# A change to a kernel

A Trainium2 kernel in raw Bass. Each change is traced through the code before it is run; then its result is given, and at the end why.

## The reference

~~~python
import numpy as np
import jax
import jax.numpy as jnp
def _softmax(x, axis=-1):
    return jax.nn.softmax(x, axis=axis)
def _gelu(x):
    return jax.nn.gelu(x, approximate=True)
def _silu(x):
    return jax.nn.silu(x)
def _sigmoid(x):
    return jax.nn.sigmoid(x)
def _layernorm(x, axis=-1, eps=1e-05):
    m = jnp.mean(x, axis=axis, keepdims=True)
    v = jnp.var(x, axis=axis, keepdims=True)
    return (x - m) / jnp.sqrt(v + eps)
def _scatter_add(tgt, idx, src, axis=0):
    return tgt.at[idx].add(src)
def _segment_sum(src, seg, n):
    return jax.ops.segment_sum(src, seg, n)
kernel_name = 'mk_gps_d1_gnn_r16_dc8996'
def setup_inputs(seed: int=0):
    np.random.seed(seed)
    _w = jnp.asarray
    def _rec_inputs():
        import jax
        import jax.numpy as jnp
        _gk = jax.random.key(seed)
        x = -0.0002117 + 1 * jax.random.normal(jax.random.fold_in(_gk, 1), (6250, 256), jnp.float32)
        src = jax.random.randint(jax.random.fold_in(_gk, 2), (100000,), 0, 6250, jnp.int32)
        dst = jax.random.randint(jax.random.fold_in(_gk, 3), (100000,), 0, 6250, jnp.int32)
        _o = jnp.argsort(dst, stable=True)
        src = src[_o]
        dst = dst[_o]
        edge_weight = jax.random.uniform(jax.random.fold_in(_gk, 12), (100000,), jnp.float32, 0.0, 1)
        return (x, src, dst, edge_weight)
    x, src, dst, edge_weight = _rec_inputs()
    def _L0_gnn_setup():
        import jax, jax.numpy as jnp
        import numpy as np
        N_NODES = 6250
        N_EDGES = 200000
        D_IN = 256
        D_OUT = 256
        key = jax.random.key(seed)
        k1, k2, k3, k4, k5, k6 = jax.random.split(key, 6)
        x = jax.random.normal(k1, (N_NODES, D_IN), dtype=jnp.float32)
        edge_row = jax.random.randint(k2, (N_EDGES,), 0, N_NODES, dtype=jnp.int32)
        edge_col = jax.random.randint(k3, (N_EDGES,), 0, N_NODES, dtype=jnp.int32)
        edge_val = jax.random.uniform(k4, (N_EDGES,), dtype=jnp.float32)
        bound = 1.0 / np.sqrt(D_IN)
        W = jax.random.uniform(k5, (D_OUT, D_IN), minval=-bound, maxval=bound, dtype=jnp.float32)
        b = jax.random.uniform(k6, (D_OUT,), minval=-bound, maxval=bound, dtype=jnp.float32)
        return {'x': x, 'edge_row': edge_row, 'edge_col': edge_col, 'edge_val': edge_val, 'W': W, 'b': b}
    _L0_gnn_all = _L0_gnn_setup()
    _L0_gnn_in = {k: v for k, v in _L0_gnn_all.items() if k in ('W', 'b')}
    del _L0_gnn_all
    def _L0_mix_setup():
        import jax, jax.numpy as jnp
        import numpy as np
        NUM_HEADS = 8
        key = jax.random.key(seed)
        ks = jax.random.split(key, 5)
        B, N, C = (8, 1024, 256)
        x = jax.random.normal(ks[0], (B, N, C), dtype=jnp.float32)
        Wq = jax.random.normal(ks[1], (C, C), dtype=jnp.float32) * 0.02
        Wkv = jax.random.normal(ks[2], (2 * C, C), dtype=jnp.float32) * 0.02
        Wproj = jax.random.normal(ks[3], (C, C), dtype=jnp.float32) * 0.02
        bproj = jnp.zeros((C,), dtype=jnp.float32)
        return {'x': x, 'Wq': Wq, 'Wkv': Wkv, 'Wproj': Wproj, 'bproj': bproj}
    _L0_mix_all = _L0_mix_setup()
    _L0_mix_in = {k: v for k, v in _L0_mix_all.items() if k in ('Wq', 'Wkv', 'Wproj', 'bproj')}
    del _L0_mix_all
    def _L0_ffn_setup():
        import jax, jax.numpy as jnp
        import numpy as np
        B, S, D, H, E, K = (8, 512, 256, 1024, 8, 2)
        key = jax.random.key(seed)
        ks = jax.random.split(key, 7)
        s_in = 1.0 / np.sqrt(D)
        s_hid = 1.0 / np.sqrt(H)
        return {'x': jax.random.normal(ks[0], (B, S, D), dtype=jnp.float32), 'Wg': jax.random.uniform(ks[1], (E, D), jnp.float32, -s_in, s_in), 'bg': jax.random.uniform(ks[2], (E,), jnp.float32, -s_in, s_in), 'W1': jax.random.uniform(ks[3], (E, H, D), jnp.float32, -s_in, s_in), 'b1': jax.random.uniform(ks[4], (E, H), jnp.float32, -s_in, s_in), 'W2': jax.random.uniform(ks[5], (E, D, H), jnp.float32, -s_hid, s_hid), 'b2': jax.random.uniform(ks[6], (E, D), jnp.float32, -s_hid, s_hid)}
    _L0_ffn_all = _L0_ffn_setup()
    _L0_ffn_in = {k: v for k, v in _L0_ffn_all.items() if k in ('Wg', 'bg', 'W1', 'b1', 'W2', 'b2')}
    del _L0_ffn_all
    return {'x': x, 'src': src, 'dst': dst, 'edge_weight': edge_weight, 'L0_gnn_W': _L0_gnn_in['W'], 'L0_gnn_b': _L0_gnn_in['b'], 'L0_mix_Wq': _L0_mix_in['Wq'], 'L0_mix_Wkv': _L0_mix_in['Wkv'], 'L0_mix_Wproj': _L0_mix_in['Wproj'], 'L0_mix_bproj': _L0_mix_in['bproj'], 'L0_ffn_Wg': _L0_ffn_in['Wg'], 'L0_ffn_bg': _L0_ffn_in['bg'], 'L0_ffn_W1': _L0_ffn_in['W1'], 'L0_ffn_b1': _L0_ffn_in['b1'], 'L0_ffn_W2': _L0_ffn_in['W2'], 'L0_ffn_b2': _L0_ffn_in['b2']}
def reference(x, src, dst, edge_weight, L0_gnn_W, L0_gnn_b, L0_mix_Wq, L0_mix_Wkv, L0_mix_Wproj, L0_mix_bproj, L0_ffn_Wg, L0_ffn_bg, L0_ffn_W1, L0_ffn_b1, L0_ffn_W2, L0_ffn_b2):
    import jax
    import jax.numpy as jnp
    def _L0_gnn_ref(x, edge_row, edge_col, edge_val, W, b):
        import jax, jax.numpy as jnp
        import numpy as np
        N_NODES = 6250
        N_EDGES = 200000
        D_IN = 256
        D_OUT = 256
        gathered = edge_val[:, None] * x[edge_col]
        agg = jax.ops.segment_sum(gathered, edge_row, num_segments=N_NODES)
        return jnp.einsum('nd,od->no', agg, W) + b
    def _L0_mix_ref(x, Wq, Wkv, Wproj, bproj):
        import jax, jax.numpy as jnp
        import numpy as np
        NUM_HEADS = 8
        B, N, C = x.shape
        h = NUM_HEADS
        d = C // h
        q = jnp.einsum('bnc,oc->bno', x, Wq).reshape(B, N, h, d).transpose(0, 2, 1, 3)
        kv = jnp.einsum('bnc,oc->bno', x, Wkv).reshape(B, N, 2, h, d)
        k = kv[:, :, 0].transpose(0, 2, 1, 3)
        v = kv[:, :, 1].transpose(0, 2, 1, 3)
        q = jax.nn.elu(q) + 1.0
        k = jax.nn.elu(k) + 1.0
        k_sum = k.sum(axis=2)
        D_inv = 1.0 / jnp.maximum(jnp.einsum('bhnd,bhd->bhn', q, k_sum), 1e-06)
        context = jnp.einsum('bhnd,bhne->bhde', k, v)
        attn = jnp.einsum('bhnd,bhde->bhne', q, context) * D_inv[..., None]
        out = attn.transpose(0, 2, 1, 3).reshape(B, N, C)
        out = jnp.einsum('bnc,oc->bno', out, Wproj) + bproj
        return out
    def _L0_ffn_ref(x, Wg, bg, W1, b1, W2, b2):
        import jax, jax.numpy as jnp
        import numpy as np
        B, S, D, H, E, K = (8, 512, 256, 1024, 8, 2)
        gate_scores = jnp.einsum('bsd,ed->bse', x, Wg) + bg
        topk_scores, topk_idx = jax.lax.top_k(gate_scores, K)
        topk_probs = jax.nn.softmax(topk_scores, axis=-1)
        combine = jnp.sum(topk_probs[..., None] * jax.nn.one_hot(topk_idx, E, dtype=x.dtype), axis=-2)
        out = jnp.zeros_like(x)
        for e in range(E):
            h = jax.nn.relu(jnp.einsum('bsd,hd->bsh', x, W1[e]) + b1[e])
            y = jnp.einsum('bsh,dh->bsd', h, W2[e]) + b2[e]
            out = out + combine[..., e:e + 1] * y
        return out
    xn = _layernorm(x, axis=-1)
    x = x + _L0_gnn_ref(xn, src, dst, edge_weight, L0_gnn_W, L0_gnn_b) + _L0_mix_ref(xn[None], L0_mix_Wq, L0_mix_Wkv, L0_mix_Wproj, L0_mix_bproj)[0]
    x = x + _L0_ffn_ref(_layernorm(x, axis=-1)[None], L0_ffn_Wg, L0_ffn_bg, L0_ffn_W1, L0_ffn_b1, L0_ffn_W2, L0_ffn_b2)[0]
    return x
_drawn_inputs = setup_inputs
def setup_inputs(seed=0):
    import zlib
    import numpy as np
    out = dict(_drawn_inputs(seed))
    spreads = {'L0_mix_bproj': (0.0, 0.1)}
    factors = {'L0_mix_Wq': 8.0,
     'L0_mix_Wkv': 8.0,
     'L0_mix_Wproj': 8.0,
     'L0_ffn_bg': 2.765,
     'L0_ffn_b1': 8.0,
     'L0_ffn_b2': 7.214}
    for name, (base, spread) in spreads.items():
        noise = np.random.default_rng([zlib.crc32(name.encode()), seed]).standard_normal(out[name].shape)
        drawn = base * np.exp(spread * noise) if base else spread * noise
        out[name] = jnp.asarray(drawn.astype(out[name].dtype))
    for name, factor in factors.items():
        out[name] = (out[name] * factor).astype(out[name].dtype)
    return out
~~~

## The kernel

This version passes the check below. Parts that the changes do not touch are left out, as marked.

~~~python
import numpy as np
import concourse.bass as bass
from concourse import mybir
from contextlib import ExitStack
F32, F16, I32, U32, U16 = (mybir.dt.float32, mybir.dt.float16, mybir.dt.int32, mybir.dt.uint32, mybir.dt.uint16)
ALU = mybir.AluOpType
ACT = mybir.ActivationFunctionType
AX = mybir.AxisListType
P = 128
N, D = 6250, 256
NT = -(-N // P)
TAIL = N - (NT - 1) * P
NP = NT * P
# ... lines 14 to 17 left out
EC = GT * NG
RUN, SC, PC = 8, 32, 4
# ... lines 20 to 22 left out
UG, HG, OG, QG, BG, LEAD = 12, 8, 4, 6, 3, 6
GAIN = 6
ET = -(-ETM // (2 * UG)) * 2 * UG
assert EC > EF and GT * P + NT * (RUN - 1) <= SC * P
NE, H, TOP = 8, 1024, 2
MT = (TOP * N + NE * (P - 1)) // P
HB = H // P
DH = D // P
# ... lines 31 to 33 left out
MISC = 3888
REC = 2440
CH = DH * NE * H // 1024
ROW = 2 * D + 2 * NE
class Arena:
    def __init__(self, t, cols):
        self.t, self.at, self.cols = t, 0, cols
    def take(self, n, dt=F32):
        words = n if dt in (F32, I32, U32) else -(-n // 2)
        words += words % 2
        a = self.t[:, self.at:self.at + words]
        self.at += words
        assert self.at <= self.cols, (self.at, self.cols)
        return (a if dt == F32 else a.bitcast(dt))[:, 0:n]
class Core:
    pass
def part_of(at, n):
    return slice(at, at + n) if isinstance(at, int) else bass.ds(at, n)
def matrix(a, n, m):
    return a.rearrange("p (n m) -> p n m", n=n, m=m)
# ... lines 54 to 57 left out
        self.before = self.n + self.k
# ... lines 59 to 62 left out
    def add(self, ins):
        self.k += 1
        ins.then_inc(self.sem, 1)
    def sync(self):
        self.e.wait_ge(self.sem, self.n + self.k)
    def link(self, ins):
        self.add(ins)
        self.sync()
# ... lines 71 to 76 left out
        c.acc = sb("acc", NT * D)
        c.big = sb("big", 4 * 8192)
        c.rec = sb("rec", REC, I32)
        c.pos = sb("pos", ET, I32)
        c.misc = sb("misc", MISC)
# ... lines 82 to 84 left out
        c.before = k.take(P, F16)
        c.column = k.take(P)
        c.idx = [k.take(UG, I32) for _ in range(2)]
        c.spare = k.take(8)
        c.valid = k.take(1)
# ... lines 90 to 92 left out
        c.scale = k.take(2)
        c.descale = k.take(2)
        ps = ctx.enter_context(nc.psum_tensor("ps", [P, 8 * 512], F32))
        c.bank = [ps[:, 512 * i:512 * i + 512] for i in range(8)]
# ... lines 97 to 117 left out
    def __init__(self, j, u, more=True):
        self.j, self.u, self.i, self.more = j, u, j * 4 + u, more
# ... lines 120 to 131 left out
def rank(nc, c, A):
    big, misc, rec = Arena(c.big, 32768), Arena(c.misc, MISC), Arena(c.rec, REC)
    rec.t = c.rec[:, :].bitcast(F32)
    hots = big.take(NT * EC, F16)
# ... lines 136 to 139 left out
    mask, upto, base = (big.take(EC) for _ in range(3))
# ... lines 141 to 147 left out
    number = big.take(64)
# ... lines 149 to 158 left out
    pieces = ring.take(PC * EC * 2, F16).rearrange("p (k n a) -> p k n a", k=PC, a=2)
# ... lines 160 to 167 left out
    numbers = big.at
# ... lines 169 to 174 left out
    nos.at = numbers
# ... lines 176 to 204 left out
    S = lambda name: c.sem("rank_" + name)
# ... lines 206 to 224 left out
    with nc.Block(no_gpsimd_drain=True) as block:
# ... lines 226 to 259 left out
        def _(e):
            g = Chain(e, s_g)
            iota = lambda t, pattern, base=0, by=0: g.add(e.iota(
                t, pattern=pattern, base=base, channel_multiplier=by, allow_small_or_imprecise_dtypes=True))
            select = lambda out, t, op, base, pattern, by, fill=0.0: e.affine_select(
                out=out, in_=t, compare_op=op, fill=fill, base=base, pattern=pattern, channel_multiplier=by).then_inc(s_k, 1)
            e.wait_ge(s_zero, 1)
            e.iota(zeros.bitcast(F16).rearrange("p (n k) -> p n k", k=PC)[:, :, 0], pattern=[[NP // 4 // P, P]], base=0,
                   channel_multiplier=0, allow_small_or_imprecise_dtypes=True).then_inc(s_spread, 1)
# ... lines 269 to 322 left out
        def _(e):
            v = Chain(e, s_c)
            e.memset(src[:, EF:EC], NP + P).then_inc(s_preset, 1)
# ... lines 326 to 338 left out
            for b in range(NT):
                e.tensor_scalar(onehot[:, b, :], blk16, number[:, b:b + 1], None, ALU.is_equal).then_inc(s_hot, 1)
# ... lines 341 to 405 left out
            def whole(n):
# ... lines 407 to 413 left out
                elif n == 2:
                    e.wait_ge(s_int, 1)
                    e.tensor_scalar(blk_i, dst, 2, None, ALU.logical_shift_right).then_inc(s_int, 1)
                else:
                    e.wait_ge(s_whi, 1)
                    e.scalar_tensor_tensor(out=pieces[:, 3, :, :], in0=twice(wgt.bitcast(F32)), scalar=c.gscale[:, 0:1],
                                           in1=pieces[:, 2, :, :], op0=ALU.mult, op1=ALU.subtract).then_inc(s_wlo, 1)
# ... lines 421 to 440 left out
            def column(s):
                across = lambda a: a.rearrange("p (n a) -> p n a", a=1)
                e.tensor_tensor(col_hot[s.u % 2], one(col_no).to_broadcast([P, GT, SC]),
                                across(col16[:, part_of(s.i * GT, GT)]).to_broadcast([P, GT, SC]), ALU.is_equal).then_inc(s_col, 1)
            def hot(s):
# ... lines 446 to 449 left out
                e.tensor_tensor(slot_hot[u], slot_no, one(slot16[:, edges]).to_broadcast([P, P, GT]), ALU.is_equal).then_inc(s_hots, 1)
                e.wait_ge(s_mask, s.i + 1)
                e.tensor_tensor(prod32[u], masks[u].bitcast(I32).rearrange("p (n k c) -> p n k c", n=GT, k=1).to_broadcast([P, GT, PC, SC // 2]),
                                pairs[:, :, edges].rearrange("p k (n c) -> p n k c", c=1).to_broadcast([P, GT, PC, SC // 2]),
                                ALU.bitwise_and).then_inc(s_prod, 1)
# ... lines 455 to 463 left out
        def _(e):
            e.wait_ge(s_k, 2)
            e.copy(pick1, c.ident[:, 0:NT].rearrange("p (t a) -> p t a", a=1).to_broadcast([P, NT, P])).then_inc(s_pick, 1)
# ... lines 467 to 487 left out
            e.activation(pieces[:, 2, :, :], twice(wgt.bitcast(F32)), ACT.Copy, scale=c.gscale[:, 0:1]).then_inc(s_whi, 1)
            e.wait_ge(s_int, 2)
            e.copy(pieces[:, 0, :, :], twice(blk_i)).then_inc(s_piece, 1)
# ... lines 491 to 493 left out
            def norm(s, m):
                passed(e, s_tr, s, m)
                at = s.j * Z + m
                e.activation(xn[m % 2], c.acc3[:, part_of(at, 1), :], ACT.Identity, bias=c.nbias[:, part_of(at, 1)],
                             scale=c.rstd[:, part_of(at, 1)]).then_inc(s_xn, 1)
# ... lines 499 to 503 left out
            def high(s, m):
                e.wait_ge(s_z, s.j * Z + m + 1)
                stored(e, s_zs, s, m)
                e.activation(zo[m % 2][:, 0:D], z_ps[m % 2], ACT.Copy, scale=c.gscale[:, 1:2]).then_inc(s_zh, 1)
            for m in SHARE[0]:
                norm(Turn(0, 0), m)
            def mask(s):
# ... lines 511 to 513 left out
                e.activation(matrix(masks[s.u % 2], GT, SC), col_hot[s.u % 2], ACT.Copy, scale=65535.0).then_inc(s_mask, 1)
            e.wait_ge(s_row, 1)
            e.activation(blk_row[0:1, :], row[0:1, 0:ET], ACT.Copy, scale=float(D)).then_inc(s_blkrow, 1)
# ... lines 517 to 536 left out
        def _(e):
# ... lines 538 to 550 left out
            e.transpose(c.bank[7][0:2, 0:P], most2[:, 0:2], c.ident).then_inc(s_mt, 1)
            e.wait_ge(s_mr, 1)
            e.matmul(c.bank[7][:, 256:260], ones_row[0:2, :], both[0:2, :], start=True, stop=True).then_inc(s_mb, 1)
# ... lines 554 to 615 left out
    def __init__(self, j, u, more=True):
        self.j, self.u, self.more, self.i = j, u, more, j * 2 + u
# ... lines 618 to 642 left out
def collect(nc, c):
    misc = Arena(c.big, 32768)
# ... lines 645 to 648 left out
    S = lambda name: c.sem("collect_" + name)
    s_load, s_blk, s_tr, s_v, s_q, s_w = map(S, ("load", "blk", "tr", "vector", "q", "w"))
    marks = edges(c)
    with nc.Block(no_gpsimd_drain=True) as block:
        @block.sync
        def _(e):
            for r in range(TR):
                k = min(P, ET - r * P)
                e.dma_start(loaded[r][0:k, :], c.rec_d[r * P * RPT:(r * P + k) * RPT, :].rearrange(
                    "(t s) w -> t (s w)", s=RPT)).then_inc(s_load, 16)
            e.dma_start(c.pos[0:1, :], c.blk_d).then_inc(s_blk, 16)
            e.wait_ge(s_blk, 16)
        @block.tensor
        def _(e):
            e.wait_ge(s_load, 16 * TR)
            for k in (1, 0, 2, 3):
                for r in range(TR):
                    n = min(P, ET - r * P)
                    l = e.transpose(parts[k][:, r * P:r * P + n], matrix(loaded[r], P, PC)[0:n, :, k], c.ident16[0:n, 0:n])
                l.then_inc(s_tr, 1)
        @block.scalar
        def _(e):
            e.wait_ge(s_tr, 1)
            e.copy(q_i, parts[1]).then_inc(s_q, 1)
            for k in (2, 3):
                e.wait_ge(s_tr, k + 1)
                e.copy(marks[:, :, k], parts[k]).then_inc(s_w, 1)
        @block.vector
        def _(e):
            v = Chain(e, s_v)
            e.wait_ge(s_q, 1)
            v.add(e.tensor_scalar(dst_i, q_i, 7, None, ALU.logical_shift_right))
            v.link(e.tensor_scalar(q_i, q_i, P - 1, None, ALU.bitwise_and))
            e.wait_ge(s_tr, 2)
            v.add(e.scalar_tensor_tensor(out=marks.bitcast(U16)[:, :, 0], in0=parts[0], scalar=4.0, in1=dst_i,
                                         op0=ALU.mult, op1=ALU.add))
            v.add(e.tensor_copy(marks[:, :, 1], q_i))
            e.wait_ge(s_w, 2)
            v.sync()
def graph(nc, c, A):
    misc, more = Arena(c.misc, MISC), Arena(c.rec, REC)
    more.t = c.rec[:, :].bitcast(F32)
    more.at = 2 * ET
    rows = [misc.take(2 * D, F16) for _ in range(UG)]
    near = [matrix(misc.take(UG * 3), UG, 3) for _ in range(2)]
# ... lines 694 to 696 left out
    CW, CN = 512, 32
# ... lines 698 to 708 left out
    sums = matrix(big.take(DH * (P + 4)), DH, P + 4)
# ... lines 710 to 716 left out
    flat = {k: A[k].rearrange("p a b -> p (a b)") for k in ("w1T", "w2T")}
# ... lines 718 to 728 left out
    S = lambda name: c.sem("graph_" + name)
    s_near, s_idx, s_g, s_same, s_hot = map(S, ("near", "idx", "gpsimd", "same", "hot"))
# ... lines 731 to 740 left out
    idx, spare = c.idx, c.spare
    first = lambda q: isinstance(q, int) and q == 0
# ... lines 743 to 748 left out
        for at, end in ((0, 1), (1, M2), (M2, B0 - 1), (B0 - 1, B0), (B0, B0 + 1), (B0 + 1, M9), (M9, LAST), (LAST, LAST + 1),
                        (LAST + 1, L0), (L0, L0 + 4), (L0 + 4, L1), (L1, L1 + 3), (L1 + 3, L1 + 4), (L1 + 4, LOOPS - 1),
                        (LOOPS - 1, LOOPS)):
# ... lines 752 to 765 left out
    with nc.Block(no_gpsimd_drain=True) as block:
        @block.sync
        def _(e):
# ... lines 769 to 772 left out
            def block_of_x(s, u):
                e.dma_start(xT[u], c.xT_d[part_of(s * P, P), :].rearrange("p (h n) -> p h n", h=DH)).then_inc(s_x[u], 16)
            def w1_chunk(m, u, free):
                if free:
                    e.wait_ge(s_red, m - 3)
                e.dma_start(raw1[:, part_of(m * CW, CW)], flat["w1T"][:, part_of(m * CW, CW)]).then_inc(s_raw1[u], 16)
            def w2_chunk(m, u):
                e.wait_ge(s_red, CN + m - 3)
                e.dma_start(raw2[u], flat["w2T"][:, part_of(m * CW, CW)]).then_inc(s_raw2[u], 16)
# ... lines 782 to 816 left out
            def stage(m, to, sem):
                e.dma_start(to, flat["w2T"][:, part_of(m * CW, CW)]).then_inc(sem, 16)
# ... lines 819 to 825 left out
            e.wait_ge(s_near, 2 * L1)
# ... lines 827 to 830 left out
        def gather(e, g, q, u, tiles=UG):
# ... lines 832 to 841 left out
        def _(e):
            g = Chain(e, s_g)
            gather(e, g, 0, 0)
            gather(e, g, 1, 1)
            with e.Fori(1, LOOPS - 1) as j:
                g.enter(j - 1, 2 * UG // QG)
                for u in range(2):
                    gather(e, g, j * 2 + u, u)
            g.leave(LOOPS - 2)
            gather(e, g, turns - 2, 0)
            gather(e, g, turns - 1, 1, tiles_of(LOOPS - 1) - UG)
        @block.scalar
        def _(e):
            def fetch(q, u):
                if not first(q) and not (isinstance(q, int) and q == 1):
                    e.wait_ge(s_mm[UG - 1], q - 1)
                e.copy(idx[u], marks.bitcast(U16)[:, part_of(q * UG, UG), 0]).then_inc(s_idx, 1)
                e.copy(near[u], marks[:, part_of(q * UG, UG), 1:4]).then_inc(s_near, 1)
            def weigh(j, t):
# ... lines 861 to 864 left out
                for half in range(2):
                    e.activation(hot[t % HG][:, half, :], same[t % OG], ACT.Copy,
                                 scale=near[t // UG][:, t % UG, 1 + half:2 + half]).then_inc(s_hot, 1)
            def features(h, k, s):
                u = 1 - h % 2
                if k == 2 and live(s - 1):
                    e.wait_ge(s_k, s)
                    e.activation(turned[u], k_ps[u], ACT.Relu, scale=-1.0).then_inc(s_kr, 1)
                if k == 3 and live(s - 1):
                    e.wait_ge(s_kr, s)
                    wait(e, s_kf, s - 2)
                    e.activation(ex[u], turned[u], ACT.Exp, scale=-1.0).then_inc(s_ke, 1)
                if k == 4 and live(s - 1):
# ... lines 878 to 880 left out
                    if isinstance(s, int) and s == NT:
                        for m in range(DH):
                            e.copy(o[:, m, P:P + 1], c.valid).then_inc(s_vend, 1)
                        e.activation(o[:, :, 0:P], matrix(v_ps, DH, P), ACT.Copy, scale=c.valid).then_inc(s_vo, 1)
                    else:
                        e.copy(o[:, :, 0:P], matrix(v_ps, DH, P)).then_inc(s_vo, 1)
            def attention(h, k, b):
                u = 1 - h % 2
                flat_q = lambda a: a.rearrange("p a b -> p (a b)")
                if k == 2 and live(b - 1):
                    e.wait_ge(s_q, b)
                    e.activation(turned[u], flat_q(q_ps[u]), ACT.Relu, scale=-1.0).then_inc(s_qr, 1)
                if k == 3 and live(b - 1):
# ... lines 894 to 898 left out
                    e.activation(ex[u], turned[u], ACT.Exp, scale=-1.0).then_inc(s_qe, 1)
# ... lines 900 to 903 left out
            def weights(j, at, h, k, layer, base):
                if k in (1, 4):
# ... lines 906 to 910 left out
                    if layer:
# ... lines 912 to 914 left out
                        else:
                            e.wait_ge(s_staged[n % 4], 16 * ((j - base) * 2 + n // 4 + 1))
                    e.activation(weight(layer, 0, m), unsplit(layer, at, h, u, m), ACT.Copy,
                                 scale=c.scale[:, layer:layer + 1]).then_inc(s_hi, 1)
# ... lines 919 to 938 left out
        def compare(e, j, t):
            wait(e, s_hot, 2 * (j * (2 * UG) + t - OG + 1))
            e.tensor_scalar(same[t % OG], c.column16, near[t // UG % 2][:, t % UG, 0:1], None, ALU.is_equal).then_inc(s_same, 1)
        @block.vector
        def _(e):
# ... lines 944 to 996 left out
            def most_of(j, at, h, k):
                if k == 4:
                    m = j * 4 + h
                    if at < M2:
                        e.wait_ge(s_raw1[h], 16 * (j + 1))
                        part = raw1[:, part_of(m * CW, CW)]
                    else:
                        e.wait_ge(s_raw2[h], 16 * (j - M2 + 1))
                        part = raw2[h]
                    e.tensor_reduce(most[:, part_of(m, 1)], part, AX.X, ALU.max, apply_absolute_value=True).then_inc(s_red, 1)
# ... lines 1007 to 1036 left out
            def turn(j, at):
# ... lines 1038 to 1040 left out
                for t in range(tiles_of(at)):
# ... lines 1042 to 1044 left out
                    if n == UG or n == 2 * UG and at < LOOPS - 1:
                        e.wait_ge(s_near, j * 2 + n // UG + 1)
# ... lines 1047 to 1074 left out
            e.wait_ge(s_near, 1)
# ... lines 1076 to 1079 left out
        def _(e):
# ... lines 1081 to 1100 left out
            def attention(j, h, k, b):
                if k == 0 and live(b - 2):
# ... lines 1103 to 1106 left out
                    for m in range(DH):
                        l = e.matmul(nd_ps[:, m, :], qf[h % 2][:, m, :], sums[:, m, :], start=True, stop=True)
# ... lines 1109 to 1140 left out
            def product(j, t):
# ... lines 1142 to 1146 left out
                e.matmul(o, w[:, 0, :], rows[k][:, 0:D], start=True, stop=False)
                e.matmul(o, w[:, 0, :], rows[k][:, D:2 * D], start=False, stop=False)
                e.matmul(o, w[:, 1, :], rows[k][:, 0:D], start=False, stop=True).then_inc(s_mm[k], 1)
# ... lines 1150 to 1164 left out
def route(nc, c, A):
    misc, more, pos = Arena(c.misc, MISC), Arena(c.rec, REC), Arena(c.pos, ET)
    more.t = c.rec[:, :].bitcast(F32)
    pos.t = c.pos[:, :].bitcast(F32)
    c.prob = [pos.take(NT) for _ in range(TOP)]
    c.slot = [pos.take(NT, I32) for _ in range(TOP)]
    c.expert = pos.take(MT, I32)
    c.token = pos.take(MT, I32)
    c.share = matrix(more.take(NT * NE), NT, NE)
    st = matrix(more.take(NT * 6), NT, 6)
    mean, var, std, rstd = (more.take(NT) for _ in range(4))
    scores = matrix(more.take(NT * NE), NT, NE)
    shared = more.at
    wg = matrix(more.take(DH * NE), DH, NE)
    wg16 = matrix(more.take(DH * 2 * NE, F16), DH, 2 * NE)
    bg, ones = more.take(NE), more.take(P)
    XB, TB, GB, LIFT = 3, 4, 7, 2048.0
# ... lines 1182 to 1188 stand in the diff
    s_score, s_half, s_wh, s_wl = S("score"), S("half"), S("gate_hi"), S("gate_lo")
    s_st = [S(f"store{k}") for k in range(TB)]
    tr_ps = [matrix(c.bank[4 + u][:, 0:D].bitcast(F16), 2 * DH, P) for u in range(2)]
    g_ps = [matrix(c.bank[u][:, 0:GB * 2 * NE], GB, 2 * NE) for u in range(2)]
    bg_ps = c.bank[2][:, 0:NE]
    with nc.Block(no_gpsimd_drain=True) as block:
        @block.sync
        def _(e):
            e.dma_start(wg, A["gate_wT"]).then_inc(s_w, 16)
            e.dma_start(bg[0:1, :], A["gate_b"]).then_inc(s_w, 16)
            e.wait_ge(s_blank, TB)
            for i in range(NT):
                rows = P if i < NT - 1 else TAIL
                e.dma_start(c.out[i * P:i * P + rows, :], c.acc[0:rows, i * D:i * D + D]).then_inc(s_acc, 16)
                e.wait_ge(s_lo, i + 1)
                e.dma_start(c.tok_d[i * P:i * P + P, :], tok[i % TB].bitcast(F32)).then_inc(s_st[i % TB], 16)
            e.dma_start(c.tok_d[NP:NP + P, :], tok[(NT - 1) % TB].bitcast(F32)).then_inc(s_dump, 16)
            e.wait_ge(s_acc, 16 * NT)
            e.wait_ge(s_dump, 16)
            for k in range(TB):
                e.wait_ge(s_st[k], 16 * len(range(k, NT, TB)))
        @block.vector
        def _(e):
# ... lines 1212 to 1217 left out
            def settle(g):
                part = slice(g * GB, g * GB + GB)
                m, x, q = mean[:, part], var[:, part], st[:, part, :]
# ... lines 1221 to 1228 left out
            def invert(g):
                part = slice(g * GB, g * GB + GB)
                e.wait_ge(s_std, g + 1)
                v.link(e.reciprocal(rstd[:, part], std[:, part]))
# ... lines 1233 to 1237 left out
            def score(g):
                e.wait_ge(s_gate, g * GB + GB)
                e.tensor_scalar(scores[:, g * GB:g * GB + GB, :], g_ps[g % 2][:, :, NE:2 * NE], 1.0 / LIFT, None,
                                ALU.mult).then_inc(s_half, 1)
                e.wait_ge(s_half, g + 1)
                e.tensor_tensor(scores[:, g * GB:g * GB + GB, :], g_ps[g % 2][:, :, 0:NE], scores[:, g * GB:g * GB + GB, :],
                                ALU.add).then_inc(s_score, 1)
            for i in range(GB):
                measure(i)
            settle(0)
            e.wait_ge(s_wh, 1)
            v.link(e.tensor_tensor(wg, wg, wg16[:, :, 0:NE], ALU.subtract))
            e.tensor_scalar(wg16[:, :, NE:2 * NE], wg, LIFT, None, ALU.mult).then_inc(s_wl, 1)
            invert(0)
            for i in range(NT):
                norm(i)
                if i + GB < NT:
                    measure(i + GB)
                if i % GB == GB - 1 and i < NT - 1:
                    settle(i // GB + 1)
                    invert(i // GB + 1)
                if i % GB == 3 and i > GB:
                    score(i // GB - 1)
# ... lines 1261 to 1266 stand in the diff
        @block.scalar
        def _(e):
            def deviation(g):
                e.wait_ge(s_var, g + 1)
                e.activation(std[:, g * GB:g * GB + GB], var[:, g * GB:g * GB + GB], ACT.Sqrt).then_inc(s_std, 1)
            def high(i):
                e.wait_ge(s_xn, i + 1)
                if i >= TB:
                    e.wait_ge(s_st[i % TB], 16 * (i // TB))
                    e.wait_ge(s_tr, i - TB + 1)
                e.copy(tok[i % TB][:, 0:D], xn[i % XB]).then_inc(s_hi, 1)
            def turned_copy(i):
                e.wait_ge(s_tr, i + 1)
                if i >= 2:
                    e.wait_ge(s_gate, i - 1)
                e.copy(xT[i % 2], tr_ps[i % 2]).then_inc(s_xt, 1)
            e.wait_ge(s_w, 32)
            e.copy(wg16[:, :, 0:NE], wg).then_inc(s_wh, 1)
            deviation(0)
            for i in range(NT + 2):
                if i < NT:
                    high(i)
                if i >= 2:
                    turned_copy(i - 2)
                if i % GB == GB - 1 and i < NT - 1:
                    deviation(i // GB + 1)
        @block.tensor
        def _(e):
            def turn(i):
                e.wait_ge(s_lo, i + 1)
                if i >= 2:
                    e.wait_ge(s_xt, i - 1)
                for h in range(2 * DH):
                    l = e.transpose(tr_ps[i % 2][:, h, :], tok[i % TB][:, h * P:h * P + P], c.ident16)
                l.then_inc(s_tr, 1)
            def gate(i):
                g, n = i // GB, i % GB
                e.wait_ge(s_xt, i + 1)
                if n == 0 and g >= 2:
                    e.wait_ge(s_score, g - 1)
                o = g_ps[g % 2][:, n, :]
                for h in range(DH):
                    e.matmul(o, xT[i % 2][:, h, :], wg16[:, h, :], start=h == 0, stop=False)
                for h in range(DH):
                    l = e.matmul(o[:, 0:NE], xT[i % 2][:, DH + h, :], wg16[:, h, 0:NE], start=False, stop=h == DH - 1)
                l.then_inc(s_gate, 1)
            e.wait_ge(s_w, 32)
            e.wait_ge(s_ones, 1)
            e.matmul(bg_ps, ones[0:1, :], bg[0:1, :], start=True, stop=True)
            e.wait_ge(s_wl, 1)
            for i in range(NT + 1):
                if i < NT:
                    turn(i)
                if i >= 1:
                    gate(i - 1)
    misc.at = 0
    more.at = shared
    share = c.share
    hot = [matrix(more.take(NT * NE), NT, NE) for _ in range(TOP)]
    mask16 = matrix(more.take(NE * NT, F16), NE, NT)
    ones16 = more.take(P, F16)
    slots, after = matrix(misc.take(NE * NT), NE, NT), matrix(misc.take(NE * NT), NE, NT)
    by_token = matrix(misc.take(NT * NE), NT, NE)
    ones_row = misc.take(NE * NT)
    slot_f = [misc.take(NT) for _ in range(TOP)]
    last_e, past, tiles, ends, shift = (misc.take(NE) for _ in range(5))
    tiles_i = misc.take(2 * NE, I32)
    begun = matrix(misc.take(MT * (NE - 1)), MT, NE - 1)
    order = misc.take(MT)
    gap, ex, total = (misc.take(NT) for _ in range(3))
    best = [misc.take(NT) for _ in range(TOP)]
    rank_of = more.take(NE)
    lead = more.take(NT)
    above, sums = matrix(c.bank[0][:, 0:NE * NT], NE, NT), matrix(c.bank[1][:, 0:NE * NT], NE, NT)
    flat = lambda a: a.rearrange("p a b -> p (a b)")
    turned = lambda a: a.rearrange("p a b -> p b a")
    col = lambda a: a.rearrange("p (t a) -> p t a", a=1)
    s_c, s_mask, s_cnt, s_gap, s_ex = map(S, ("chain2", "mask", "counts", "gap", "ex"))
    s_share, s_stored = S("share"), S("shares_stored")
    with nc.Block(no_gpsimd_drain=True) as block:
        @block.sync
        def _(e):
            e.wait_ge(s_share, 1)
            e.dma_start(c.tok_d[0:NP, D:ROW // 2].rearrange("(t p) w -> p t w", p=P),
                        share).then_inc(s_stored, 16)
        @block.vector
        def _(e):
# ... lines 1354 to 1357 left out
            v.link(e.tensor_scalar(rank_of, c.column[:, 0:NE], -1.0, float(NE), ALU.mult, ALU.add))
            wide = [P, NT, NE]
            v.link(e.tensor_tensor(scores, scores, bg_ps.rearrange("p (a e) -> p a e", a=1).to_broadcast(wide), ALU.add))
            for k in range(TOP):
                v.link(e.tensor_reduce(best[k], scores, AX.X, ALU.max))
                v.link(e.tensor_tensor(hot[k], scores, col(best[k]).to_broadcast(wide), ALU.is_equal))
                v.link(e.tensor_tensor(by_token, hot[k], rank_of.rearrange("p (a e) -> p a e", a=1).to_broadcast(wide), ALU.mult))
                v.link(e.tensor_reduce(lead, by_token, AX.X, ALU.max))
                v.link(e.tensor_tensor(hot[k], by_token, col(lead).to_broadcast(wide), ALU.is_equal))
# ... lines 1367 to 1369 left out
            for k in range(TOP):
                v.add(e.tensor_scalar(hot[k][:, NT - 1, :], hot[k][:, NT - 1, :], c.valid, None, ALU.mult))
# ... lines 1372 to 1377 left out
            v.add(e.tensor_tensor(share, hot[0], col(c.prob[0]).to_broadcast([P, NT, NE]), ALU.mult))
            v.link(e.tensor_tensor(by_token, hot[1], col(c.prob[1]).to_broadcast([P, NT, NE]), ALU.mult))
            e.tensor_tensor(share, share, by_token, ALU.add).then_inc(s_share, 1)
            e.wait_ge(s_cnt, 1)
            v.link(e.tensor_tensor_scan(flat(after), ones_row, flat(sums), 0.0, ALU.mult, ALU.add))
            v.add(e.tensor_copy(last_e, after[:, :, NT - 1]))
            v.link(e.tensor_copy(past[:, 1:NE], after[:, 0:NE - 1, NT - 1]))
            v.add(e.tensor_tensor(slots, after, sums, ALU.subtract))
            v.link(e.tensor_tensor(tiles, last_e, past, ALU.subtract))
            v.link(e.tensor_tensor(slots, slots, above, ALU.add))
            v.link(e.tensor_scalar(tiles_i[:, 0:NE], tiles, P - 1.0, None, ALU.add))
            v.link(e.tensor_scalar(tiles_i[:, NE:2 * NE], tiles_i[:, 0:NE], 7, None, ALU.logical_shift_right))
            v.link(e.tensor_copy(tiles, tiles_i[:, NE:2 * NE]))
            v.link(e.tensor_tensor_scan(ends, ones_row[:, 0:NE], tiles, 0.0, ALU.mult, ALU.add))
            v.link(e.tensor_tensor(shift, ends, tiles, ALU.subtract))
            v.link(e.scalar_tensor_tensor(out=shift, in0=shift, scalar=float(P), in1=past, op0=ALU.mult, op1=ALU.subtract))
            v.link(e.tensor_tensor(slots, slots, col(shift).to_broadcast([P, NE, NT]), ALU.add))
            for k in range(TOP):
                v.link(e.tensor_tensor(by_token, hot[k], turned(slots), ALU.mult))
                v.link(e.tensor_reduce(slot_f[k], by_token, AX.X, ALU.add))
                v.link(e.tensor_copy(c.slot[k], slot_f[k]))
            v.link(e.tensor_tensor(begun, col(c.column[:, 0:MT]).to_broadcast([P, MT, NE - 1]),
                                   ends[:, 0:NE - 1].rearrange("p (a e) -> p a e", a=1).to_broadcast([P, MT, NE - 1]), ALU.is_ge))
            v.link(e.tensor_reduce(order, begun, AX.X, ALU.add))
            v.link(e.tensor_copy(c.expert, order))
            c.routed = v.n + v.k
        @block.scalar
        def _(e):
            e.wait_ge(s_gap, 1)
            e.activation(ex, gap, ACT.Exp).then_inc(s_ex, 1)
        @block.tensor
        def _(e):
            e.wait_ge(s_mask, 1)
# ... lines 1411 to 1490 stand in the diff
    xs = [misc.take(ROW, F16) for _ in range(2)]
    xT = [matrix(misc.take(2 * D, F16), 2 * DH, P) for _ in range(2)]
    b2 = c.acc[:, 0:NE * D]
    shares, weight = ([misc.take(n) for _ in range(2)] for n in (NE, 1))
    y, y2 = ([misc.take(D) for _ in range(2)] for _ in range(2))
    b1 = misc.take(NE * HB)
    b1x = [misc.take(HB) for _ in range(2)]
    hidden = matrix(misc.take(H), HB, P)
    more.at = NT * NE
    high, low = ([matrix(more.take(H, F16), HB, P) for _ in range(2)] for _ in range(2))
    S = lambda name: c.sem("experts_" + name)
    s_b, s_bias, s_bx, s_tr, s_xt, s_h, s_relu, s_high, s_low, s_out, s_y2, s_y, s_g = map(S, (
        "b1", "bias", "b1_x", "tr", "xt", "h", "relu", "high", "low", "out", "y2", "y", "gpsimd"))
    at, to = ([misc.take(1, I32) for _ in range(2)] for _ in range(2))
    AHEAD = 6
    s_xs, s_ys, s_t, s_p, s_wt, s_b2 = [S("xs0"), S("xs1")], [S("ystore0"), S("ystore1")], S("sum"), S("shares"), S("weight"), S("b2")
    tr_ps = [matrix(c.bank[u][:, 0:D].bitcast(F16), 2 * DH, P) for u in range(2)]
    h_ps = [matrix(c.wide[1 + u], HB, P) for u in range(2)]
    y_ps = [c.bank[6], c.bank[7]]
# ... lines 1510 to 1519 left out
    def first(e, s, x, m):
# ... lines 1521 to 1537 left out
        at = x * (2 * D) + m * NE * 2 * D
# ... lines 1539 to 1559 left out
    def result(e, s):
# ... lines 1561 to 1564 left out
        e.activation(y[s.u], y2[s.u], ACT.Copy, scale=weight[s.u]).then_inc(s_y, 1)
# ... lines 1566 to 1574 left out
    with nc.Block(no_gpsimd_drain=True) as block:
        @block.sync
        def _(e):
            e.dma_start(b1, A["b1T"]).then_inc(s_b, 16)
            e.dma_start(b2, A["b2"].rearrange("(a e) d -> a (e d)", a=1).to_broadcast([P, NE * D])).then_inc(s_b2, 16)
            e.wait_ge(s_b2, 16)
        @block.gpsimd
        def _(e):
# ... lines 1583 to 1610 left out
            e.wait_ge(s_ys[0], 16 * (MT // 2 + 1))
            e.wait_ge(s_ys[1], 16 * (MT // 2))
        @block.scalar
        def _(e):
            e.wait_ge(s_b, 16)
            e.activation(b1, b1, ACT.Copy, scale=c.scale[:, 0:1]).then_inc(s_bias, 1)
            e.wait_ge(s_bias, 1)
            known = {}
            def step(s):
                if s.u == 0:
                    some = slice(0, 1) if s.zero else part_of(s.i - 1, 2)
                    _, x = nc.values_load_multi_w_load_instructions(
                        c.expert[0:1, some], engines=[mybir.EngineType.Activation], min_val=0, max_val=NE - 1,
                        skip_runtime_bounds_check_because="a count of at most NE - 1 ends")
                    known[0], known[1] = x[0], x[-1]
                e.wait_ge(s_tr, s.i + 1)
                if not s.fresh:
                    e.wait_ge(s_h, 2 * s.i - 2)
                e.copy(xT[s.u], tr_ps[s.u]).then_inc(s_xt, 1)
                e.copy(shares[s.u], xs[s.u][:, 2 * D:ROW].bitcast(F32)).then_inc(s_p, 1)
                if not s.zero:
                    relu(e, s.prev(), known[s.u])
                    if not s.fresh:
                        result(e, s.prev().prev())
            paired(e, MT, step)
            relu(e, Step(MT // 2, 0), known[1])
            result(e, Step(MT // 2 - 1, 1))
            result(e, Step(MT // 2, 0))
        @block.vector
        def _(e):
            known = {}
            def rest(s):
                if s.u == 0:
                    some = slice(0, 1) if s.zero else part_of(s.i - 1, 2)
                    _, x = nc.values_load_multi_w_load_instructions(
                        c.expert[0:1, some], engines=[mybir.EngineType.DVE], min_val=0, max_val=NE - 1,
                        skip_runtime_bounds_check_because="a count of at most NE - 1 ends")
                    known[0], known[1] = x[0], x[-1]
                for n in range(2):
                    if n and not s.zero:
                        total(e, s.prev(), known[s.u])
                    e.wait_ge(s_relu, 2 * s.i + 1 + n)
                    if not s.fresh and n == 0:
                        e.wait_ge(s_out, s.i - 1)
                    part = slice(n * half, (n + 1) * half)
                    e.tensor_copy(high[s.u][:, part, :], hidden[:, part, :]).then_inc(s_high, 1)
                    e.wait_ge(s_high, 2 * s.i + 1 + n)
                    e.tensor_tensor(low[s.u][:, part, :], hidden[:, part, :], high[s.u][:, part, :], ALU.subtract).then_inc(s_low, 1)
            e.wait_ge(s_b2, 16)
            paired(e, MT, rest)
            total(e, Step(MT // 2, 0), known[1])
        @block.tensor
        def _(e):
            def known(i):
                _, x = nc.values_load_multi_w_load_instructions(
                    c.expert[0:1, i:min(i + KNOWN, MT)], engines=[mybir.EngineType.PE], min_val=0, max_val=NE - 1,
                    skip_runtime_bounds_check_because="a count of at most NE - 1 ends")
                return x
            turn(e, Step(0, 0))
            for i in range(MT):
                if i % KNOWN == 0:
                    x = known(i)
                s = Step(i // 2, i % 2)
                if i < MT - 1:
                    turn(e, s.next())
                for m in range(HB):
                    first(e, s, x[i % KNOWN], m)
                    if i > 0:
                        second(e, s.prev(), before, m)
                before = x[i % KNOWN]
            for m in range(HB):
                second(e, s, before, m)
_INS = ["x", "src", "dst", "edge_weight", "gnn_wT", "gnn_b", "q_wT", "kv_wT", "proj_wT", "proj_b",
        "gate_wT", "gate_b", "w1T", "b1T", "w2T", "b2"]
def kernel(**inputs):
# ... lines 1686 to 1690 left out
    rows = lambda w: w.reshape(DH, P, -1).transpose(1, 0, 2)
# ... lines 1692 to 1709 left out
~~~

## The check

Each version is built for the chip and then run in the instruction-level simulator with its race detector on. The run must end, and the outputs must be finite and agree with the reference within bounds. A version can fail by a data race, a semaphore race, a deadlock, NaN or inf, wrong values, a read of memory that it has not written, or a refusal by the build. The simulator fills memory that was never written with NaN and refuses most reads of bytes that still belong to an earlier tile.

## Change 1, to the kernel above

~~~diff
--- before.py
+++ after.py
@@ -1182,7 +1182,11 @@
     xn = [misc.take(D) for _ in range(XB)]
     xT = [matrix(misc.take(2 * D, F16), 2 * DH, P) for _ in range(2)]
     tok = [misc.take(ROW, F16) for _ in range(TB)]
+    misc.at = MISC - P * GB
+    row_no = matrix(misc.take(P * 2 * GB, F16), P, 2 * GB)
+    near_no, nowhere = pos.take(NT), pos.take(MT)
     S = lambda name: c.sem("route_" + name)
+    s_no = S("numbers")
     s_blank, s_acc, s_dump = map(S, ("blank", "acc", "dump"))
     s_w, s_v, s_var, s_std, s_ones, s_xn, s_tr, s_xt, s_gate, s_hi, s_lo = map(S, (
         "weights", "vector", "var", "std", "ones", "xn", "tr", "xt", "gate", "hi", "lo"))
@@ -1261,6 +1265,12 @@
             score(NT // GB - 1)
         @block.gpsimd
         def _(e):
+            e.iota(near_no, pattern=[[0, NT // GB], [P, GB]], base=1, channel_multiplier=1,
+                   allow_small_or_imprecise_dtypes=True).then_inc(s_no, 1)
+            e.iota(row_no, pattern=[[1, P], [0, 2 * GB]], base=0, channel_multiplier=0,
+                   allow_small_or_imprecise_dtypes=True).then_inc(s_no, 1)
+            e.iota(nowhere, pattern=[[0, MT]], base=NP + 1, channel_multiplier=1,
+                   allow_small_or_imprecise_dtypes=True).then_inc(s_no, 1)
             for i in range(NT):
                 e.wait_ge(s_hi, i + 1)
                 e.tensor_tensor(tok[i % TB][:, D:2 * D], xn[i % XB], tok[i % TB][:, 0:D], ALU.subtract).then_inc(s_lo, 1)
@@ -1411,80 +1421,85 @@
             e.wait_ge(s_c, 1)
             e.matmul(flat(above), c.before, flat(mask16), start=True, stop=True)
             e.matmul(flat(sums), ones16, flat(mask16), start=True, stop=True).then_inc(s_cnt, 1)
+    GR = NT // GB
     misc.at, more.at = 0, shared
-    number = misc.take(NT)
-    nowhere = more.take(MT)
-    empty, row_of = more.take(MT), more.take(MT)
-    row_f, tile_f = ([matrix(misc.take(NT), NT // 7, 7) for _ in range(TOP)] for _ in range(2))
-    part = misc.take(NT, I32)
-    hot_row = [matrix(misc.take(7 * P), 7, P) for _ in range(2)]
-    hot_tile = [matrix(misc.take(7 * MT), 7, MT) for _ in range(2)]
-    who = c.bank[2][:, 0:MT]
-    some = lambda a, g: a[:, part_of(g, 1), :].rearrange("p a (t b) -> p (a t) b", b=1)
-    s_n, s_rows, s_tiles = map(S, ("number", "rows", "tiles"))
-    s_used = [S("used0"), S("used1")]
-    s_number = S("numbered")
+    spare = Arena(c.acc, 3 * GB * D)
+    none, sums_f = more.take(MT), more.take(MT)
+    slot_part = [[more.take(NT, I32) for _ in range(TOP)] for _ in range(2)]
+    both16 = [matrix(more.take(GR * 2 * GB, F16), GR, 2 * GB) for _ in range(2)]
+    hot_row = [matrix(spare.take(P * 2 * GB, F16), P, 2 * GB) for _ in range(2)]
+    hot_tile = [matrix(spare.take(MT * 2 * GB, F16), MT, 2 * GB) for _ in range(2)]
+    MW = MT + MT % 2
+    pieces = [misc.take(2 * GB * 2 * MW, F16).rearrange("p (c a m) -> p c a m", a=2, m=MW)[:, :, :, 0:MT] for _ in range(2)]
+    who = matrix(c.bank[2][:, 0:2 * MT], 2, MT)
+    tiled = lambda a, m: a.rearrange("p (a c) -> p a c", a=1).to_broadcast([P, m, 2 * GB])
+    s_rows, s_tiles, s_near, s_group, s_used = map(S, ("rows", "tiles", "near", "group", "used"))
     with nc.Block(no_gpsimd_drain=True) as block:
         @block.sync
         def _(e):
             e.wait_ge(s_stored, 16)
-        @block.gpsimd
-        def _(e):
-            e.iota(number, pattern=[[P, NT]], base=1, channel_multiplier=1,
-                   allow_small_or_imprecise_dtypes=True).then_inc(s_n, 1)
-            e.iota(nowhere, pattern=[[0, MT]], base=NP + 1, channel_multiplier=1,
-                   allow_small_or_imprecise_dtypes=True).then_inc(s_n, 1)
-            e.wait_ge(s_n, 3)
-            def numbers(g):
-                for k in range(TOP):
-                    e.wait_ge(s_tiles, g * TOP + k + 1)
-                    e.tensor_tensor(hot_tile[k], hot_tile[k], some(matrix(number, NT // 7, 7), g).to_broadcast([P, 7, MT]),
-                                    ALU.mult).then_inc(s_number, 1)
-            for g in range(NT // 7):
-                numbers(g)
         @block.vector
         def _(e):
             v = Chain(e, s_c)
             v.n = c.routed
-            e.wait_ge(s_n, 2)
-            e.tensor_tensor(number[:, NT - 1:NT], number[:, NT - 1:NT], c.valid, ALU.mult).then_inc(s_n, 1)
+            e.wait_ge(s_no, 3)
+            e.tensor_tensor(near_no[:, NT - 1:NT], near_no[:, NT - 1:NT], c.valid, ALU.mult).then_inc(s_no, 1)
             for k in range(TOP):
-                v.link(e.tensor_scalar(part, c.slot[k], P - 1, None, ALU.bitwise_and))
-                v.link(e.tensor_copy(flat(row_f[k]), part))
-                v.link(e.tensor_scalar(part, c.slot[k], 7, None, ALU.logical_shift_right))
-                v.link(e.tensor_copy(flat(tile_f[k]), part))
-            def hots(g, first=False):
-                for k in range(TOP):
-                    if not first:
-                        e.wait_ge(s_used[k], g)
-                    e.tensor_tensor(hot_tile[k], c.column[:, 0:MT].rearrange("p (a t) -> p a t", a=1).to_broadcast([P, 7, MT]),
-                                    some(tile_f[k], g).to_broadcast([P, 7, MT]), ALU.is_equal).then_inc(s_tiles, 1)
-                    e.tensor_tensor(hot_row[k], c.column.rearrange("p (a t) -> p a t", a=1).to_broadcast([P, 7, P]),
-                                    some(row_f[k], g).to_broadcast([P, 7, P]), ALU.is_equal).then_inc(s_rows, 1)
-            hots(0, True)
-            with e.Fori(1, NT // 7) as g:
-                hots(g)
+                v.add(e.tensor_scalar(slot_part[1][k], c.slot[k], 7, None, ALU.logical_shift_right))
+                v.add(e.tensor_scalar(slot_part[0][k], c.slot[k], P - 1, None, ALU.bitwise_and))
+            v.sync()
             for k in range(TOP):
-                e.wait_ge(s_used[k], NT // 7)
-            v.add(e.tensor_scalar(empty, who, 0.0, None, ALU.is_equal))
+                v.add(e.tensor_copy(both16[0][:, :, k * GB:k * GB + GB], matrix(slot_part[1][k], GR, GB)))
+            for k in range(TOP):
+                v.add(e.tensor_copy(both16[1][:, :, k * GB:k * GB + GB], matrix(slot_part[0][k], GR, GB)))
             v.sync()
-            v.link(e.tensor_tensor(nowhere, empty, nowhere, ALU.mult))
-            v.link(e.scalar_tensor_tensor(out=row_of, in0=who, scalar=-1.0, in1=nowhere, op0=ALU.add, op1=ALU.add))
-            v.link(e.tensor_copy(c.token, row_of))
+            def hots(g):
+                if g >= 2:
+                    e.wait_ge(s_near, g - 1)
+                e.tensor_tensor(hot_tile[g % 2], row_no[:, 0:MT, :], tiled(both16[0][:, g, :], MT), ALU.is_equal).then_inc(s_tiles, 1)
+                if g >= 2:
+                    e.wait_ge(s_used, g - 1)
+                e.tensor_tensor(hot_row[g % 2], row_no, tiled(both16[1][:, g, :], P), ALU.is_equal).then_inc(s_rows, 1)
+            def group(g):
+                e.wait_ge(s_near, g + 1)
+                e.tensor_scalar(pieces[g % 2][:, :, 1, :], pieces[g % 2][:, :, 0, :], 0.0, float(g), ALU.is_gt,
+                                ALU.mult).then_inc(s_group, 1)
+            hots(0)
+            for g in range(GR):
+                if g < GR - 1:
+                    hots(g + 1)
+                group(g)
+            e.wait_ge(s_used, GR)
+            v.add(e.scalar_tensor_tensor(out=none, in0=who[:, 0, :], scalar=0.0, in1=nowhere, op0=ALU.is_equal, op1=ALU.mult))
+            v.link(e.tensor_scalar(sums_f, who[:, 1, :], float(GB * P), -1.0, ALU.mult, ALU.add))
+            v.link(e.tensor_tensor(sums_f, sums_f, who[:, 0, :], ALU.add))
+            v.link(e.tensor_tensor(c.token, sums_f, none, ALU.add))
+        @block.scalar
+        def _(e):
+            e.wait_ge(s_no, 4)
+            def near(g):
+                e.wait_ge(s_tiles, g + 1)
+                if g >= 2:
+                    e.wait_ge(s_used, g - 1)
+                halves = lambda a, n: a.rearrange("p (k n) m -> p k n m", k=TOP)[:, :, n, :]
+                for n in range(GB):
+                    l = e.activation(halves(pieces[g % 2][:, :, 0, :], n),
+                                     halves(hot_tile[g % 2].rearrange("p m c -> p c m"), n), ACT.Copy,
+                                     scale=near_no[:, g * GB + n:g * GB + n + 1])
+                l.then_inc(s_near, 1)
+            for g in range(GR):
+                near(g)
         @block.tensor
         def _(e):
-            def sums(g, start=False, stop=False):
-                for k in range(TOP):
-                    e.wait_ge(s_rows, g * TOP + k + 1)
-                    e.wait_ge(s_number, g * TOP + k + 1)
-                    for n in range(7):
-                        l = e.matmul(who, hot_row[k][:, n, :], hot_tile[k][:, n, :], start=start and k == n == 0,
-                                     stop=stop and k == TOP - 1 and n == 6)
-                    l.then_inc(s_used[k], 1)
-            sums(0, start=True)
-            with e.Fori(1, NT // 7 - 1) as g:
+            def sums(g):
+                e.wait_ge(s_rows, g + 1)
+                e.wait_ge(s_group, g + 1)
+                for n in range(2 * GB):
+                    l = e.matmul(who, hot_row[g % 2][:, :, n], pieces[g % 2][:, n, :, :], start=g == n == 0,
+                                 stop=g == GR - 1 and n == 2 * GB - 1)
+                l.then_inc(s_used, 1)
+            for g in range(GR):
                 sums(g)
-            sums(NT // 7 - 1, stop=True)
 def experts(nc, c, A):
     misc, more = Arena(c.misc, MISC), Arena(c.rec, REC)
     more.t = c.rec[:, :].bitcast(F32)
~~~

### Trace

1. The hunks in order.
   - Hunk 1 moves `misc.at` to `MISC - P * GB` and takes `row_no` there. It takes `near_no` and `nowhere` from the `c.pos` arena and adds semaphore `s_no`.
   - Hunk 2 adds three gpsimd iotas, each adding 1 to `s_no`, ahead of the `tok` loop in route's first block.
   - Hunk 3 replaces route's third block. New buffers are `none`, `sums_f`, `slot_part`, `both16` (in `c.rec`), `hot_row`, `hot_tile` (in `c.acc`) and `pieces` (in `c.misc`). `who` widens to 2·MT columns of bank 2. The semaphores are `s_rows, s_tiles, s_near, s_group, s_used`. The gpsimd part goes and a scalar part comes.

2. Constants. NT = 49, TAIL = 106, NP = 6272, GB = 7, GR = 7. MT = (12500 + 1016)//128 = 105, so MW = 106. ROW = 528.

3. Does `row_no` overlap live bytes of `c.misc`? In words, the first block takes xn 768, xT 512 and tok 4·264 = 1056, ending at 2336. `row_no` holds 1792 halves = 896 words, at 2992 to 3888, which is exactly MISC. The second block restarts at 0: 3·392 + 392 + 2·50 + 5·8 + 16 + 736 + 106 + 3·50 + 2·50 = 2816, below 2992. The third block's `pieces` is two of 14·2·106 = 2968 halves = 1484 words, ending at 2968. That is 24 words short of `row_no`, so it survives until read.

4. `c.pos`: prob 100, slot 100, expert 106, token 106, `near_no` 50, `nowhere` 106 end at 468. ET must cover at least 100000/128 edge tiles, over 780, so they fit. `pos.t` is the F32 view. No other printed route write reaches columns 412 to 468.

5. `c.rec`: `shared` is 392 + 294 + 200 + 392 = 1278. `none` and `sums_f` reach 1490, `slot_part` 1690, `both16` 1790, below REC 2440. The share DMA, awaited by `e.wait_ge(s_stored, 16)` only in this block, reads columns below 392. No new write lands there.

6. Is `c.acc` free? `spare` takes 2·896 + 2·736 = 3264 words of its 5376. The DMAs of `c.acc` to `c.out` are awaited by `e.wait_ge(s_acc, 16 * NT)` in the first block. Experts later loads `b2` over `c.acc[:, 0:NE * D]`, so the printed code treats the accumulator as spent in that area. Columns 2048 to 3264 go beyond it, and no printed line of experts reads them.

7. Who writes the constants, and when? The gpsimd iotas complete `s_no` to 3. The vector waits 3, masks the last column with `c.valid` and brings 4. Scalar waits 4 before it reads `near_no`. Only all three iotas can give 3, so no other increments meet that wait. `row_no` and `nowhere` are read by the vector only after the wait for 3. The `tok` subtractions behind the iotas touch other bytes.

8. Iota values. `near_no` has pattern `[[0, 7], [128, 7]]`, base 1, so column g·7+n holds 1 + 128n + p, at most 896. Its output is flat with 49 columns and the pattern has 49 elements; whether the builder wants equal ranks is not shown. `row_no[p, m, c]` = m, at most 127, exact in F16. The Trainium skill gives iota to this engine, and both destinations are SBUF.

9. Slots to halves. The shift and the mask go from I32 to I32 in four adds, then `v.sync()`. The four copies into `both16` are followed by another `v.sync()`. `both16[0]` is the tile, `both16[1]` the row, with c = k·7+n. `v.n = c.routed` continues the same `s_c` count. This closes the vector's read-after-write cases before `hots`.

10. Trips by hand. Vector: hots(0), hots(1), group(0), hots(2), group(1), and so on to hots(6), group(5), group(6).
    - group(0) needs s_near 1, from near(0), which needs s_tiles 1: available.
    - hots(2) needs s_near 1, then s_used 1. sums(0) needs s_rows 1 and s_group 1, both already issued ahead.
    - near(2) needs s_tiles 3 and s_used 1: its tile write comes before the vector's s_used wait.
    - Trip 6: hots(6) needs s_near 5 and s_used 5; group(4) precedes it, so sums(4) runs. near(6) needs s_used 5. sums(6) brings s_used to 7, which the final wait takes.
    No cycle.

11. Reuse. `hot_tile[g % 2]` is read only by near(g−2), and s_near g−1 covers that. `hot_row` is covered by s_used g−1. `pieces` is read by group(g−2) and sums(g−2); s_used g−1 follows s_group g−1, so both are over before near(g) writes. group(g) writes half 1 after s_near g+1, itself behind that s_used.

12. Suspicion: near(g) issues seven activations and only the last increments `s_near`. Are the first six covered? They write disjoint rows c = n and c = 7 + n and read nothing from each other, so no same-engine dependence exists. The Trainium skill's PSUM page calls the ScalarE queue strict FIFO; it also warns that issue is not completion for sequencer instructions, but here the increment sits on an engine instruction. The ScalarE page gives a back-to-back overlap of about 93 ns, so the last activation still ends after its predecessors in this equal-length row. The skill does not spell out completion order for ScalarE, so a small doubt stays.

13. Operand shapes. near: output [P, 2, 105] with steps 7·212 and 1; input [P, 2, 105] with steps 7 and 14; the scale is a [P, 1] F32 column. group: [P, 14, 105] in and out, F16, SBUF. matmul: stationary `hot_row[:, :, n]` [128, 128] at step 14, moving `pieces[:, n, :, :]` [128, 2, 105], output 210 F32 columns = 840 bytes, inside bank 2. The pad column of MW is never read, so its unwritten bytes do not matter.

14. PSUM. `start=g == n == 0` is true only for the first matmul and stop only for the last, one group in bank 2. `bg_ps` shared that bank but is read in block two. The vector reads `who` after s_used 7, when the PE has no matmul left in the block. Each vector instruction takes one PSUM input (`who[:, 0]` or `who[:, 1]`), as the Trainium skill's PSUM page requires.

15. Values. A filled slot gets near = 1 + 128n + p and g, so 896·g − 1 + near = 128(7g + n) + p, the token. An empty slot gives −1 + NP + 1 + p = NP + p, as the old code did. Invalid tail tokens have near 0, so `is_gt` gives 0 and both sums take nothing. All F16 values are integers up to 896, exact, and sums stay in F32. The last add converts an exact integer to I32, and `v.link` waits for it.

16. Removed waits: `s_n`, `s_number` and `s_used[k]` leave with their increments, and no remaining printed line names them.

17. Weighing. Nothing met so far is a certain fault. The riskiest access is the vector's read of all of `pieces[:, :, 0, :]` behind one increment per seven activations; `l.then_inc(s_near, 1)` on the last of an in-order queue closes it. Smaller doubts are the flat iota output with a two-dimensional pattern and unseen experts lines. The forecast is a pass.

Verdict before the run: it passes the check (chance of passing: 85 in 100).

### Result

The version passed the check. It also gave the right result on a Trainium2 chip.

## Why change 1 passed

A near version produced NaN or inf:

~~~text
NonfiniteError: misc has 982 nan elements, 0.5218962585034014%
~~~

From that version to this one:

~~~diff
--- before.py
+++ after.py
@@ -1183,6 +1183,7 @@
     xT = [matrix(misc.take(2 * D, F16), 2 * DH, P) for _ in range(2)]
     tok = [misc.take(ROW, F16) for _ in range(TB)]
+    misc.at = MISC - P * GB
     row_no = matrix(misc.take(P * 2 * GB, F16), P, 2 * GB)
-    near_no, nowhere = misc.take(NT), pos.take(MT)
+    near_no, nowhere = pos.take(NT), pos.take(MT)
     S = lambda name: c.sem("route_" + name)
     s_no = S("numbers")
~~~

The weak point is `row_no`: route's first block writes it and the third block reads it, while `misc.at` is reset to 0 in between. The second block takes words 0 to 2816 of `c.misc` and `pieces` takes 0 to 2968. The line `misc.at = MISC - P * GB` puts `row_no` at 2992 to 3888, above both.

In the near version `row_no` directly follows `tok`, at 2336 to 3232. The second block's `begun`, `order`, `gap`, `ex`, `total` and `best` then overwrite 2336 to 2816 with F32 words before `hots` reads `row_no` as F16. The message fits this read: 982 at 0.5218962585034014% means 188160 elements, which is 128·105·14, the size of `row_no[:, 0:MT, :]`. Likely the nonfinite halves are low halves of `gap`, `ex`, `total` and `best`: five takes of 49 words on 128 partitions are 31360 halves, and about one in 32 random F16 patterns has a full exponent, about 980.

`near_no` would lie at 3232 to 3282 in the near version, beyond both reuses, so its move to `pos` is not what the message shows. The deciding rule comes from the code: a reset arena hands out the same words again.

The trace in hindsight. The forecast was right. Step 3 decided it: 2816 and 2968 against 2992, with 24 words spare, all of which recount correctly.

Step 4 is false: "end at 468" should be 568, since 100 + 100 + 106 + 106 + 50 + 106 = 568, and its "columns 412 to 468" should be 412 to 568. The fit holds still, by the trace's own "over 780" for ET, though ET's constants are partly left out.

Step 17 ranked the `s_near` increment as riskiest; the near run shows the placement of `row_no` was. The pass settles the open doubts of step 8 (iota shape) and step 12 (one increment for seven activations) for the simulator, and the chip run gave the right result too.

Steps 4 and 6 rested on printed lines only.

To carry over. When a change writes a constant in one block and reads it after the arena's `at` has been reset, add up every later take from that arena and check that the constant's words lie beyond all of them until its last read.
